# A change to a kernel

A Trainium2 kernel in raw Bass. Each change is traced through the code before it is run; then its result is given, and at the end why.

## The inputs

From the reference program:

~~~python
kernel_name = 'mk_flamingo_gated_d2_seqx_r4_afc3c6'
~~~

The reference program's inputs, by name, type and shape:

~~~text
x: float32 [32, 100, 256]
ctx_768: float32 [32, 361, 192]
mask_BxS2_bk0: bool [32, 361]
g_xattn: float32 [2]
g_ffn: float32 [2]
L0_xattn_Wq: float32 [256, 512]
L0_xattn_Wk: float32 [192, 512]
L0_xattn_Wv: float32 [192, 512]
L0_xattn_Wo: float32 [512, 256]
L0_xattn_bo: float32 [256]
L0_ffn_moe_router: float32 [256, 8]
L0_ffn_moe_w13: float32 [8, 256, 1024]
L0_ffn_moe_w2: float32 [8, 512, 256]
L1_xattn_ln_x_g: float32 [192]
L1_xattn_ln_x_b: float32 [192]
L1_xattn_ln_l_g: float32 [256]
L1_xattn_ln_l_b: float32 [256]
L1_xattn_qn_g: float32 [64]
L1_xattn_kn_g: float32 [64]
L1_xattn_Wq: float32 [256, 256]
L1_xattn_Wkv: float32 [512, 192]
L1_xattn_Wlkv: float32 [512, 256]
L1_xattn_Wo: float32 [256, 256]
L1_xattn_bo: float32 [256]
L1_ffn_Wg: float32 [16, 256]
L1_ffn_W1: float32 [16, 256, 256]
L1_ffn_b1: float32 [16, 256]
L1_ffn_W2: float32 [16, 256, 256]
L1_ffn_b2: float32 [16, 256]
L1_ffn_W3: float32 [16, 256, 256]
L1_ffn_b3: float32 [16, 256]
~~~

## The kernel

This version passes the check below. Parts that the changes do not touch are left out, as marked.

~~~python
from contextlib import ExitStack
import numpy as np
import concourse.bass as bass
from concourse import mybir
F32 = mybir.dt.float32
I32 = mybir.dt.int32
U32 = mybir.dt.uint32
U8 = mybir.dt.uint8
ALU = mybir.AluOpType
ACT = mybir.ActivationFunctionType
AX = mybir.AxisListType.X
B, N, D = 32, 100, 256
S, C = 361, 192
TOKENS = B * N
P = 128
SPARE = P
CH = 121
NCH = 3
SP = CH * NCH
# ... lines 20 to 26 stand in the diff
GROUPS, TOPG = 4, 2
ROUTE_SCALE = 2.5
LN_EPS = 1e-5
RMS_EPS = 1e-8
NEG = -1e30
def most_tiles(experts, top):
    return (TOKENS * top + experts * (P - 1)) // P
class Lane:
    def __init__(self, sem, events, step=1):
        self.sem, self.events, self.step = sem, list(events), step
        self.seen = 0
        assert len(set(self.events)) == len(self.events)
    def post(self, ins, event):
        assert self.events[self.seen % len(self.events)] == event, (self.sem, event, self.seen)
        self.seen += 1
        ins.then_inc(self.sem, self.step)
    def wait(self, eng, rnd, event):
        k = (self.events.index(event) + 1) * self.step
        value = rnd * (len(self.events) * self.step) + k
# ... lines 46 to 51 stand in the diff
    for engine, off, fn in steps:
        if engine == name:
# ... lines 54 to 67 left out
def build(nc, a, out):
    top = ExitStack()
    dram = {}
    for n, e, t in ((0, E0, most_tiles(E0, TOP0)), (1, E1, most_tiles(E1, TOP1))):
        rows = e * REGION + (t + 3) * P
        dram[f"table{n}"] = nc.dram_tensor(f"table{n}", (rows, 2), I32, kind="Internal").ap()
        dram[f"xn{n}"] = nc.dram_tensor(f"xn{n}", (TOKENS + SPARE, D), F32, kind="Internal").ap()
    dram["acc0"] = nc.dram_tensor("acc0", (TOKENS + SPARE, D), F32, kind="Internal").ap()
    dram["acc1"] = out
    def maker(stack):
        def sb(name, shape, dt=F32):
            return stack.enter_context(nc.sbuf_tensor(name, list(shape), dt))
        def ps(name, shape):
            return stack.enter_context(nc.psum_tensor(name, list(shape), F32))
        def lane(name, events, step=1):
            return Lane(stack.enter_context(nc.semaphore(name)), events, step)
        return sb, ps, lane
    with top:
        sb, ps, lane = maker(top)
        c = dict(
            settled=top.enter_context(nc.semaphore("settled")),
            ident=sb("ident", [P, P]), before=sb("before", [N, N]), ones=sb("ones", [N, N]),
# ... lines 90 to 95 left out
            wq1=sb("wq1", [P, 2, I1]), wkv1=sb("wkv1", [CK, 2, 2 * I1]), wlkv1=sb("wlkv1", [P, 2, 2 * I1]),
# ... lines 97 to 123 left out
def setup(nc, maker, a, dram, c):
    stack = ExitStack()
    with stack:
        sb, ps, lane = maker(stack)
# ... lines 128 to 132 left out
        st = lane("setup_stores", ["s"], 16)
        w_ready = c["w_ready"]
        with nc.Block() as block:
# ... lines 136 to 179 left out
                dve.post(v.tensor_tensor(c["qk_s"][:, :], c["qk_g"][:, 0:1], c["qk_g"][:, 1:2], ALU.mult), "c1")
                dve.wait(v, 0, "c1")
                v.tensor_scalar(c["qk_s"][:, :], c["qk_s"][:, :], DH ** -0.5, None, ALU.mult)
# ... lines 183 to 186 left out
            def _(s):
                pool.wait(s, 0, "i")
                for n in range(2):
# ... lines 190 to 196 left out
                    s.dma_start(dram[f"xn{n}"][TOKENS:TOKENS + SPARE], zero[:, :]).then_inc(st.sem, 16)
                    s.dma_start(dram[f"acc{n}"][TOKENS:TOKENS + SPARE], zero[:, :]).then_inc(st.sem, 16)
                    st.seen += 2
                s.wait_ge(w_ready.sem, 16 * c["w_loads"])
                act.post(s.activation(c["tg"][:, :], c["gates"][:, :], ACT.Tanh), "tg")
                s.wait_ge(st.sem, 16 * st.seen)
def attention(nc, maker, a, dram, c, layer):
    L0 = layer == 0
# ... lines 205 to 211 stand in the diff
    table, acc, xn_rows = dram[f"table{layer}"], dram[f"acc{layer}"], dram[f"xn{layer}"]
    ident, neghalf = c["ident"], c["neghalf"]
    L = str(layer)
    stack = ExitStack()
    with stack:
        sb, ps, lane = maker(stack)
        psS = ps("psS" + L, [P, 2, 512])
        psT = ps("psT" + L, [P, 2, 512])
        psO = ps("psO" + L, [P, 512])
# ... lines 221 to 223 left out
        xb = sb("xb" + L, [N, 2, D])
        st = sb("st" + L, [N, 6])
        mv = sb("mv" + L, [N, 2])
        rstd = sb("rstd" + L, [N, 2])
        xn = sb("xn_a" + L, [N, 2, D])
# ... lines 229 to 240 stand in the diff
        st1 = sb("st1" + L, [N, 6])
        mv1 = sb("mv1" + L, [N, 2])
# ... lines 243 to 255 left out
        slot = sb("slot" + L, [N, 2, TOP1, 2], I32)
        slot_w = slot[:, :, :, 1].bitcast(F32)
# ... lines 258 to 275 stand in the diff
            gtop = sb("gtop", [N, 8])
            gidx = sb("gidx", [N, 8], U32)
# ... lines 278 to 280 left out
        ld_x = lane("ld_x" + L, ["x"], 16)
        ld_c = lane("ld_c" + L, ["c"] if L0 else ["c0", "c1", "m"], 16)
# ... lines 283 to 317 stand in the diff
                   "sum", "rcp", "w2", "w3"])
        Y_dve = lane("Y_dve" + L, ["x1", "stat", "mv", "xm"] + router + ["tok", "slot", "hit", "pos", "posi"])
        Y_act = lane("Y_act" + L, ["xt", "e"])
        Y_pool = lane("Y_pool" + L, ["ve", "rstd"])
        def bank(par, use):
            j = uses.index(use)
            before = (uses[j - 2], 0) if j >= 2 else (uses[j - 2 + len(uses)], 1)
            return psJ[:, (par * len(uses) + j) % 2, :], before
# ... lines 326 to 333 stand in the diff
                ready(v, b)
                dve.post(v.bn_stats(stt[:, :], src), stat)
                dve.wait(v, b, stat)
# ... lines 337 to 350 left out
        def p_bias(steps, off, par):
            def g0(g, b):
                ld_x.wait(g, b, "x")
                Y_dve.wait(g, b - 2, "x1")
                P_pool.post(g.tensor_tensor(xb[:, par, :], x[:, par, :], bo[:, :], ALU.add), "xb")
            steps.append(("pool", off, g0))
# ... lines 357 to 363 stand in the diff
            ph = bank(par, use)[0]
            def pe(t, b):
                ld_c.wait(t, b, "c")
                free_bank(t, b, par, use)
                for k in range(2):
                    mm = t.matmul(ph[:, 0:SP], c["wk0"][:, k, m * P:(m + 1) * P], cT[:, par, k, :], start=k == 0, stop=k == 1)
                P_pe.post(mm, use)
            def ac(s, b):
                P_pe.wait(s, b, use)
                P_act.post(s.activation(kT[:, par, m, :], ph[:, 0:SP], ACT.Copy), use)
            steps += [("pe", off, pe), ("act", off, ac)]
        def p_v0(steps, off, par, ch):
            use = f"v{ch}"
            ph = bank(par, use)[0]
            def pe(t, b):
                free_bank(t, b, par, use)
                for k in range(2):
                    mm = t.matmul(ph[0:CH, :], cT[:, par, k, ch * CH:(ch + 1) * CH], c["wv0"][:, k, :], start=k == 0, stop=k == 1)
                P_pe.post(mm, use)
            def dv(v, b):
# ... lines 384 to 393 stand in the diff
                P_pe.post(mm, "xt")
# ... lines 395 to 400 stand in the diff
                for m in range(pairs):
                    for k in range(2):
                        mm = t.matmul(pq[:, m * N:(m + 1) * N], c["wq0"][:, k, m * P:(m + 1) * P], xT[:, k, :],
                                      start=k == 0, stop=k == 1)
                P_pe.post(mm, "q")
            def dv(v, b):
                P_pe.wait(v, b, "q")
                for half in range(2):
                    r = slice(half * DH, (half + 1) * DH)
# ... lines 410 to 458 stand in the diff
                ph = bank(par, "lt")[0]
                for k in range(2):
                    ins = s.activation(lT[:, k, :], ph[:, k * N:(k + 1) * N], ACT.Identity,
                                       bias=c["lt_b"][:, k:k + 1], scale=c["lt_g"][:, k:k + 1])
                P_act.post(ins, "lt")
# ... lines 464 to 470 stand in the diff
                        mm = t.transpose(ph[0:CK, j * CH:(j + 1) * CH], cn[:, par, j, k * CK:(k + 1) * CK], ident[0:CH, 0:CH])
                    P_pe.post(mm, f"ct{k}")
                def ac(s, b, k=k):
                    P_pe.wait(s, b, f"ct{k}")
                    ph = bank(par, f"ct{k}")[0]
                    P_act.post(s.activation(cTn[:, k, :], ph[0:CK, 0:SP], ACT.Identity,
# ... lines 477 to 554 stand in the diff
                if L0:
                    X_act.wait(t, b if p else b - 1, f"e{(hh - 2) % heads}")
                else:
                    X_dve.wait(t, b if p else b - 1, f"a{(hh - 2) % heads}")
                X_pe.post(t.matmul(psS[0:N, h, 0:keys], qz[:, par, hh, :], kT[:, par, p, :], start=True, stop=True), f"s{hh}")
            q2 = (2 * p) % 4
            def dv(v, b):
                if L0:
                    X_pe.wait(v, b, f"s{2 * p + 1}")
# ... lines 564 to 570 stand in the diff
                    settle(v, c)
                    X_dve.post(v.tensor_tensor_reduce(prob[:, hh, :], psS[0:N, h, 0:keys], mb[:, par, :], 1.0, -3e38,
                                                      ALU.add, ALU.max, nm[:, hh:hh + 1]), f"a{hh}")
                X_dve.wait(v, b, f"a{2 * p + 1}")
                X_dve.post(v.tensor_scalar(nm[:, q2:q2 + 2], nm[:, q2:q2 + 2], -1.0, None, ALU.mult), f"m{p}")
            def ac(s, b, h):
                hh = 2 * p + h
# ... lines 578 to 584 stand in the diff
                X_act.post(s.activation(dst, src, ACT.Exp, bias=nm[:, q:q + 1], accum_out=rs[:, q:q + 1]), f"e{hh}")
# ... lines 586 to 590 left out
        def x_norm(steps, off, par, p):
            q2 = (2 * p) % 4
            def dv(v, b):
                X_act.wait(v, b, f"e{2 * p + 1}")
                X_dve.post(v.reciprocal(rc[:, q2:q2 + 2], rs[:, q2:q2 + 2]), f"r{p}")
            def po(g, b):
                X_dve.wait(g, b, f"r{p}")
                settle(g, c)
                for h in range(2):
                    q = q2 + h
                    X_pool.post(g.tensor_scalar(prob[:, q, :], prob[:, q, :], rc[:, q:q + 1], 1.0, ALU.mult, ALU.mult),
# ... lines 602 to 641 stand in the diff
                for half in range(2):
                    r = slice(half * DH, (half + 1) * DH)
                    ins = s.activation(oT[r, p, :], psO[r, half * N:(half + 1) * N], ACT.Copy)
                X_act.post(ins, f"o{p}")
            steps += [("pe", off, pe), ("act", off, ac)]
        def y_out(steps, off, par):
# ... lines 648 to 653 left out
            def dv(v, b):
                Y_pe.wait(v, b, "wo")
                P_pool.wait(v, b, "xb")
                st_x.wait(v, b - 2, "xm")
                Y_dve.post(v.scalar_tensor_tensor(x1[:, par, :], psY[0:N, 0:D], tg_x, xb[:, par, :], ALU.mult, ALU.add), "x1")
# ... lines 659 to 671 stand in the diff
                for k in range(2):
                    mm = t.transpose(psY[:, k * N:(k + 1) * N], xm[:, par, k * P:(k + 1) * P], ident[0:N, 0:N])
                Y_pe.post(mm, "xt")
            def ac(s, b):
                Y_pe.wait(s, b, "xt")
                Y_act.post(s.activation(xmT[:, :, :], psY[:, 0:2 * N].rearrange("p (k n) -> p k n", k=2), ACT.Copy), "xt")
            steps += [("pe", off, pe), ("act", off, ac)]
        def y_route(steps, off, par):
            def pe(t, b):
                Y_act.wait(t, b, "xt")
                for k in range(2):
                    mm = t.matmul(psY[0:N, 0:experts_n], xmT[:, k, :], wr[:, k, :], start=k == 0, stop=k == 1)
                Y_pe.post(mm, "lg")
# ... lines 685 to 734 left out
                seq(v, b, v.tensor_reduce(tmp[:, 0:1], top_v[:, 0:topk], AX, ALU.add), "sum")
# ... lines 736 to 744 left out
        def y_dispatch(steps, off, par):
            def pe(t, b):
                Y_dve.wait(t, b, "cho")
                t.matmul(psY[0:N, 0:experts_n], c["before"][:, :], chosen[:, 0:experts_n], start=True, stop=True)
                Y_pe.post(t.matmul(psY[0:N, 2 * E1:2 * E1 + experts_n], c["ones"][:, :], chosen[:, 0:experts_n],
                                   start=True, stop=True, skip_group_check=True), "rk")
            def dv(v, b):
# ... lines 752 to 764 left out
                Y_dve.wait(v, b, "pos")
                Y_dve.post(v.tensor_copy(pos[:, par, 0:topk], pos_f[:, 0:topk]), "posi")
            def po(g, b):
                Y_dve.wait(g, b, "posi")
                st_s.wait(g, b - 1, f"k{topk - 1}")
                settle(g, c)
                for k in range(topk):
# ... lines 772 to 836 stand in the diff
        with nc.Block() as block:
# ... lines 838 to 876 stand in the diff
                v.memset(prob[:, :, :], 0.0)
                for e in range(experts_n):
                    v.memset(c["base"][:, e:e + 1], float(e * REGION))
                if L0:
                    v.memset(cT[:, :, :, :], 0.0)
# ... lines 882 to 891 stand in the diff
            def _(t):
                init.wait(t, 0, "i")
                rounds("pe", t)
            @block.gpsimd
            def _(g):
# ... lines 897 to 904 stand in the diff
    E, topk, F = (E0, TOP0, F0) if L0 else (E1, TOP1, F1)
    NT = most_tiles(E, topk)
    table, acc, xn_rows = dram[f"table{layer}"], dram[f"acc{layer}"], dram[f"xn{layer}"]
    ident = c["ident"]
# ... lines 909 to 911 left out
    KF = F // P
# ... lines 913 to 916 left out
        sb, ps, lane = maker(stack)
# ... lines 918 to 1084 left out
        def rounds(name, eng):
            run_rounds(name, eng, prologue(), iteration, epilogue(), NT, 4, head, 0)
# ... lines 1087 to 1117 left out
                seq(v.scalar_tensor_tensor(tf[:, 1, :], tf[:, 0, :], float(REGION), tf[:, 2, :], ALU.mult, ALU.add), "row")
# ... lines 1119 to 1169 left out
    args = {n: nc.dram_tensor(f"in_{n}", v.shape, _mybir.dt.from_np(v.dtype), kind="ExternalInput").ap()
            for n, v in laid.items()}
# ... lines 1172 to 1175 left out
~~~

## The check

Each version is built for the chip and then run in the instruction-level simulator with its race detector on. The run must end, and the outputs must be finite and agree with the reference within bounds. A version can fail by a data race, a semaphore race, a deadlock, NaN or inf, wrong values, a read of memory that it has not written, or a refusal by the build. The simulator fills memory that was never written with NaN and refuses most reads of bytes that still belong to an earlier tile. The race detector takes semaphore waits and drains, with what follows from them, as order. Queue order serves between TensorE's matmuls and transposes, except in the row-tile case below; on another engine it does not order a compute instruction's write after an earlier compute instruction's read, whatever the distance. It also counts as data races, when nothing orders them, two engines on one PSUM bank and 32-partition quadrant, reads included; two matmuls from different row tiles of one tiling mode into one bank and quadrant; and two Pool instructions in which different Q7 cores both read or both write the same 16 partitions, the cores being counted from each operand's start partition. A wait on an engine's compute instruction covers its earlier compute instructions. Most reads of SBUF or PSUM bytes last written under another tensor's name are refused, padding included.

## Change 1, to the kernel above

~~~diff
--- before.py
+++ after.py
@@ -20,7 +20,7 @@
 CK = 96
 H0, H1, DH = 8, 4, 64
 I0, I1 = H0 * DH, H1 * DH
-K1 = SP + N
+K1 = SP + CH
 REGION = TOKENS
 E0, TOP0, F0 = 8, 2, 512
 E1, TOP1, F1 = 16, 4, 256
@@ -46,6 +46,14 @@
         if isinstance(value, int) and value <= 0:
             return
         eng.wait_ge(self.sem, value)
+class Group:
+    def __init__(self, lanes):
+        self.lanes = lanes
+        self.of = {e: l for l in lanes for e in l.events}
+    def post(self, ins, event):
+        self.of[event].post(ins, event)
+    def wait(self, eng, rnd, event):
+        self.of[event].wait(eng, rnd, event)
 def settle(eng, c):
     eng.sem_inc(c["settled"], 1)
 def emit(steps, name, eng, base):
@@ -205,7 +213,7 @@
     heads = H0 if L0 else H1
     pairs = heads // 2
     keys = SP if L0 else K1
-    chunks = [CH] * NCH if L0 else [CH] * NCH + [N]
+    nch = NCH if L0 else NCH + 1
     experts_n, topk = (E0, TOP0) if L0 else (E1, TOP1)
     tg_x, tg_f = c["tg"][0:N, layer:layer + 1], c["tg"][0:N, 2 + layer:3 + layer]
     wo, wr, bo = c[f"wo{layer}"], c[f"wr{layer}"], c[f"bo{layer}"]
@@ -229,12 +237,16 @@
         xT = sb("xT" + L, [P, 2, N])
         qz = sb("qz" + L, [P, 2, heads, N])
         kT = sb("kT" + L, [P, 2, pairs, keys])
-        vv = sb("vv" + L, [CH, 2, len(chunks), heads * DH])
+        if L0:
+            vv = sb("vv0", [CH, 2, NCH, I0])
+        else:
+            kv = sb("kv", [CH, 2, NCH + 2, 2 * I1])
+            vv = kv[:, :, 0:nch, I1:2 * I1]
         prob = sb("prob" + L, [N, 4, keys])
         nm = sb("nm" + L, [N, 4])
         rs = sb("rs" + L, [N, 4])
         rc = sb("rc" + L, [N, 4])
-        pT = sb("pT" + L, [CH, 2, len(chunks), 2 * N])
+        pT = sb("pT" + L, [CH, 2, 2, nch, N])
         oT = sb("oT" + L, [P, pairs, N])
         x1 = sb("x1" + L, [N, 2, D])
         xm = sb("xm" + L, [N, 2, D])
@@ -258,18 +270,16 @@
         if L0:
             cT = sb("cT" + L, [CK, 2, 2, SP])
         else:
-            xl = sb("xl", [N, D])
+            cn = ctx = sb("ctx", [CH, 2, NCH, C])
+            xl = sb("xl", [N, 2, D])
             lT = xT
-            ctx = sb("ctx", [CH, 2, NCH, C])
             cst = sb("cst", [CH, NCH, 6])
             cmv = sb("cmv", [CH, NCH, 2])
             crs = sb("crs", [CH, 2, NCH])
-            cn = sb("cn", [CH, 2, NCH, C])
             cTn = sb("cTn", [CK, 2, SP])
-            sq = sb("sq", [CH, 2, I1])
-            ss = sb("ss", [CH, 5, H1])
-            rk = sb("rk", [CH, 5, H1])
-            kn = sb("kn", [CH, 2, I1])
+            sq = sb("sq", [CH, NCH + 2, I1])
+            ss = sb("ss", [CH, NCH + 2, H1])
+            rk = sb("rk", [CH, NCH + 2, H1])
             m8 = sb("m8", [N, 2, S], U8)
             mb = sb("mb", [N, 2, K1])
             gmax = sb("gmax", [N, 8])
@@ -283,35 +293,29 @@
         st_x = lane("st_x" + L, ["x1", "xm"], 16)
         st_s = lane("st_s" + L, ["k%d" % k for k in range(topk)], 16)
         init = lane("init" + L, ["i"])
-        evac_v = "act"
+        def group(name, *stages):
+            return Group([lane(f"{name}_{k}{L}", events) for k, events in enumerate(stages)])
+        each_pair, each_head = range(pairs), range(heads)
         if L0:
-            uses = ["k0", "k1", "k2", "k3", "v0", "v1", "v2", "xt", "q"]
+            N_dve, N_pool = lane("N_dve0", ["stat", "mv", "xn"]), lane("N_pool0", ["ve", "rstd"])
+            uses = ["xt", "k0", "k1", "q", "k2", "k3", "v0", "v1", "v2"]
             owner = dict(k0="act", k1="act", k2="act", k3="act", v0="dve", v1="dve", v2="dve", xt="act", q="dve")
-            P_dve = lane("P_dve" + L, ["stat", "mv", "xn", "v0", "v1", "v2", "q"])
-            P_act = lane("P_act" + L, ["k0", "k1", "k2", "k3", "xt"])
-            P_pool = lane("P_pool" + L, ["ve", "rstd", "xb"])
-            P_pe = lane("P_pe" + L, uses)
+            P_pool = lane("P_pool0", ["xb"])
         else:
-            uses = ["lt", "ct0", "ct1", "q", "kv0", "qt", "kv1", "kt0", "kv2", "kt1", "kv3", "kt2", "kt3"]
-            owner = {u: "dve" for u in uses} | dict(lt="act", ct0="act", ct1="act")
-            P_dve = lane("P_dve" + L, [
-                "stat", "mv", "xn", "stat2", "mv2", "xl", "cstat", "cmv", "cn",
-                "ssq", "q", "ss0", "kv0", "qt", "ss1", "kv1", "kt0", "ss2", "kv2", "kt1", "ss3", "kv3", "kt2", "kt3"])
-            P_act = lane("P_act" + L, ["lt", "ct0", "ct1", "sqq", "sq0", "v0", "sq1", "v1", "sq2", "v2", "sq3", "v3"])
-            P_pool = lane("P_pool" + L, ["ve", "rstd", "ve2", "rstd2", "cve", "crs", "mb", "xb"] +
-                          [f"{w}{j}" for j in "q0123" for w in ("ms", "rk")])
-            P_pe = lane("P_pe" + L, uses)
-        X_pe = lane("X_pe" + L, sum([[f"s{2 * p}", f"s{2 * p + 1}"] + ([f"o{p - 1}"] if p else []) +
-                                     [f"t{2 * p}", f"t{2 * p + 1}"] for p in range(pairs)], []) + [f"o{pairs - 1}"])
-        if L0:
-            X_dve = lane("X_dve" + L, sum([[f"m{p}", f"r{p}", f"t{2 * p}", f"t{2 * p + 1}"] for p in range(pairs)], []))
-        else:
-            X_dve = lane("X_dve" + L, sum([[f"a{2 * p}", f"a{2 * p + 1}", f"m{p}", f"r{p}", f"t{2 * p}", f"t{2 * p + 1}"]
-                                           for p in range(pairs)], []))
-        X_act = lane("X_act" + L, sum([[f"e{2 * p}", f"e{2 * p + 1}"] + ([f"o{p - 1}"] if p else []) +
-                                       ([f"t{2 * p}", f"t{2 * p + 1}"] if not L0 else [])
-                                       for p in range(pairs)], []) + [f"o{pairs - 1}"])
-        X_pool = lane("X_pool" + L, [f"n{h}" for h in range(heads)])
+            N_dve = lane("N_dve1", ["stat", "mv", "xn", "stat2", "mv2", "xl", "cstat", "cmv", "cn"])
+            N_pool = lane("N_pool1", ["ve", "rstd", "ve2", "rstd2", "cve", "crs", "mb"])
+            uses = ["lt", "ct0", "ct1", "q", "kv0", "kv1", "kv2", "kv3", "qt", "kt0", "kt1"]
+            owner = {u: "act" for u in uses} | dict(qt="dve")
+            P_pool = lane("P_pool1", ["ms", "rk", "xb"])
+        P_pe = lane("P_pe" + L, uses)
+        P_dve = lane("P_dve" + L, [u for u in uses if owner[u] == "dve"] if L0 else ["ss", "kn", "qt"])
+        acts = [u for u in uses if owner[u] == "act"]
+        P_act = lane("P_act" + L, acts if L0 else acts[:-2] + ["sq"] + acts[-2:])
+        X_pe = group("X_pe", [f"s{h}" for h in each_head], [f"t{p}" for p in each_pair], [f"o{p}" for p in each_pair])
+        X_dve = group("X_dve", sum([([] if L0 else [f"a{2 * p}", f"a{2 * p + 1}"]) + [f"m{p}"] for p in each_pair], []),
+                      [f"r{p}" for p in each_pair], [f"t{p}" for p in each_pair])
+        X_act = group("X_act", [f"e{h}" for h in each_head], [f"o{p}" for p in each_pair])
+        X_pool = lane("X_pool" + L, [f"n{h}" for h in each_head])
         Y_pe = lane("Y_pe" + L, ["wo", "xt", "lg", "rk"])
         router = (["lg", "top", "idx", "idf", "hot", "cho", "d", "w0", "w1", "w2", "w3"] if L0 else
                   ["s0", "s1", "gm", "gt", "gi", "gf", "gh", "go", "gk", "msk", "top", "idx", "idf", "hot", "cho",
@@ -326,8 +330,6 @@
         def free_bank(eng, b, par, use):
             prev, back = bank(par, use)[1]
             (P_act if owner[prev] == "act" else P_dve).wait(eng, b - back, prev)
-            if prev.startswith("kv"):
-                P_act.wait(eng, b - back, "v" + prev[2:])
         def layer_norm(add, src, dst, stt, mvt, rst, dve, pool, names, ready, free=None):
             stat, mvn, ve, rn, done = names
             def d1(v, b):
@@ -357,7 +359,7 @@
         def p_norm0(steps, off, par):
             def add(e, fn):
                 steps.append((e, off, fn))
-            layer_norm(add, x[:, par, :], xn[:, par, :], st, mv, rstd, P_dve, P_pool,
+            layer_norm(add, x[:, par, :], xn[:, par, :], st, mv, rstd, N_dve, N_pool,
                        ("stat", "mv", "ve", "rstd", "xn"), lambda v, b: ld_x.wait(v, b, "x"))
         def p_k0(steps, off, par, m):
             use = f"k{m}"
@@ -384,10 +386,10 @@
                 P_pe.wait(v, b, use)
                 P_dve.post(v.tensor_copy(vv[:, par, ch, :], ph[0:CH, :]), use)
             steps += [("pe", off, pe), ("dve", off, dv)]
-        def p_q0(steps, off, par):
-            ph, pq = bank(par, "xt")[0], bank(par, "q")[0]
+        def p_xt0(steps, off, par):
+            ph = bank(par, "xt")[0]
             def pe1(t, b):
-                P_dve.wait(t, b, "xn")
+                N_dve.wait(t, b, "xn")
                 free_bank(t, b, par, "xt")
                 for k in range(2):
                     mm = t.transpose(ph[:, k * N:(k + 1) * N], xn[:, par, k * P:(k + 1) * P], ident[0:N, 0:N])
@@ -395,6 +397,9 @@
             def ac(s, b):
                 P_pe.wait(s, b, "xt")
                 P_act.post(s.activation(xT[:, :, :], ph[:, 0:2 * N].rearrange("p (k n) -> p k n", k=2), ACT.Copy), "xt")
+            steps += [("pe", off, pe1), ("act", off, ac)]
+        def p_q0(steps, off, par):
+            pq = bank(par, "q")[0]
             def pe2(t, b):
                 P_act.wait(t, b, "xt")
                 free_bank(t, b, par, "q")
@@ -410,49 +415,47 @@
                     ins = v.tensor_scalar(qz[r, par, half:heads:2, :], pq[r, 0:pairs * N].rearrange("p (m n) -> p m n", m=pairs),
                                           DH ** -0.5, None, ALU.mult)
                 P_dve.post(ins, "q")
-            steps += [("pe", off, pe1), ("act", off, ac), ("pe", off, pe2), ("dve", off, dv)]
+            steps += [("pe", off, pe2), ("dve", off, dv)]
         def p_norm1(steps, off, par):
             def add(e, fn):
                 steps.append((e, off, fn))
-            layer_norm(add, x[:, par, :], xn[:, par, :], st, mv, rstd, P_dve, P_pool,
+            layer_norm(add, x[:, par, :], xn[:, par, :], st, mv, rstd, N_dve, N_pool,
                        ("stat", "mv", "ve", "rstd", "xn"), lambda v, b: ld_x.wait(v, b, "x"))
-            layer_norm(add, xn[:, par, :], xl[:, :], st, mv, rstd, P_dve, P_pool,
-                       ("stat2", "mv2", "ve2", "rstd2", "xl"), lambda v, b: P_dve.wait(v, b, "xn"),
-                       lambda v, b: P_pe.wait(v, b - 1, "lt"))
+            layer_norm(add, xn[:, par, :], xl[:, par, :], st, mv, rstd, N_dve, N_pool,
+                       ("stat2", "mv2", "ve2", "rstd2", "xl"), lambda v, b: N_dve.wait(v, b, "xn"))
             def d1(v, b):
                 ld_c.wait(v, b, "m")
                 for j in range(NCH):
                     ins = v.bn_stats(cst[:, j, :], ctx[:, par, j, :])
-                P_dve.post(ins, "cstat")
-                P_dve.wait(v, b, "cstat")
+                N_dve.post(ins, "cstat")
+                N_dve.wait(v, b, "cstat")
                 settle(v, c)
                 for j in range(NCH):
                     ins = v.bn_aggr(cmv[:, j, :], cst[:, j, :])
-                P_dve.post(ins, "cmv")
+                N_dve.post(ins, "cmv")
             def g1(g, b):
-                P_dve.wait(g, b, "cmv")
+                N_dve.wait(g, b, "cmv")
                 settle(g, c)
-                P_pool.post(g.tensor_scalar(crs[:, 0, :], cmv[:, :, 1], LN_EPS, 1.0, ALU.add, ALU.mult), "cve")
-                P_pool.wait(g, b, "cve")
-                P_pool.post(g.tensor_tensor(crs[:, 1, :], crs[:, 0, :], neghalf[0:CH, 0:NCH], ALU.pow), "crs")
+                N_pool.post(g.tensor_scalar(crs[:, 0, :], cmv[:, :, 1], LN_EPS, 1.0, ALU.add, ALU.mult), "cve")
+                N_pool.wait(g, b, "cve")
+                N_pool.post(g.tensor_tensor(crs[:, 1, :], crs[:, 0, :], neghalf[0:CH, 0:NCH], ALU.pow), "crs")
                 X_dve.wait(g, b - 2, f"a{heads - 1}")
                 settle(g, c)
-                P_pool.post(g.tensor_scalar(mb[:, par, 0:S], m8[:, par, :], -NEG, NEG, ALU.mult, ALU.add), "mb")
+                N_pool.post(g.tensor_scalar(mb[:, par, 0:S], m8[:, par, :], -NEG, NEG, ALU.mult, ALU.add), "mb")
             def d2(v, b):
-                P_pool.wait(v, b, "crs")
-                P_pe.wait(v, b - 2, "ct1")
+                N_pool.wait(v, b, "crs")
                 for j in range(NCH):
                     ins = v.tensor_scalar(cn[:, par, j, :], ctx[:, par, j, :], cmv[:, j, 0:1], crs[:, 1, j:j + 1],
                                           ALU.subtract, ALU.mult)
-                P_dve.post(ins, "cn")
+                N_dve.post(ins, "cn")
             add("dve", d1), add("pool", g1), add("dve", d2)
         def p_t1(steps, off, par):
             def pe(t, b):
-                P_dve.wait(t, b, "xl")
+                N_dve.wait(t, b, "xl")
                 free_bank(t, b, par, "lt")
                 ph = bank(par, "lt")[0]
                 for k in range(2):
-                    mm = t.transpose(ph[:, k * N:(k + 1) * N], xl[:, k * P:(k + 1) * P], ident[0:N, 0:N])
+                    mm = t.transpose(ph[:, k * N:(k + 1) * N], xl[:, par, k * P:(k + 1) * P], ident[0:N, 0:N])
                 P_pe.post(mm, "lt")
             def ac(s, b):
                 P_pe.wait(s, b, "lt")
@@ -464,7 +467,7 @@
             steps += [("pe", off, pe), ("act", off, ac)]
             for k in range(2):
                 def pe(t, b, k=k):
-                    P_dve.wait(t, b, "cn")
+                    N_dve.wait(t, b, "cn")
                     free_bank(t, b, par, f"ct{k}")
                     ph = bank(par, f"ct{k}")[0]
                     for j in range(NCH):
@@ -477,78 +480,81 @@
                                             bias=c["cx_b"][:, k:k + 1], scale=c["cx_g"][:, k:k + 1]), f"ct{k}")
                 steps += [("pe", off, pe), ("act", off, ac)]
         def p_qkv1(steps, off, par, j):
-            use = "q" if j == "q" else f"kv{j}"
+            use = "q" if j == nch else f"kv{j}"
             ph = bank(par, use)[0]
-            rows = N if j in ("q", 3) else CH
-            row = 4 if j == "q" else j
-            nbuf = 0 if j == "q" else (j + 1) % 2
+            latents = j >= NCH
+            rows, cols = N if latents else CH, I1 if j == nch else 2 * I1
+            wt = c["wq1"] if j == nch else c["wlkv1"] if latents else c["wkv1"]
             def pe(t, b):
                 free_bank(t, b, par, use)
-                P_act.wait(t, b, "lt" if j in ("q", 3) else "ct1")
+                P_act.wait(t, b, "lt" if latents else "ct1")
                 for k in range(2):
-                    if j == "q":
-                        mm = t.matmul(ph[0:rows, 0:I1], lT[:, k, :], c["wq1"][:, k, :], start=k == 0, stop=k == 1)
-                    elif j == 3:
-                        mm = t.matmul(ph[0:rows, :], lT[:, k, :], c["wlkv1"][:, k, :], start=k == 0, stop=k == 1)
-                    else:
-                        mm = t.matmul(ph[0:rows, :], cTn[:, k, j * CH:(j + 1) * CH], c["wkv1"][:, k, :], start=k == 0, stop=k == 1)
+                    lhs = lT[:, k, :] if latents else cTn[:, k, j * CH:(j + 1) * CH]
+                    mm = t.matmul(ph[0:rows, 0:cols], lhs, wt[:, k, :], start=k == 0, stop=k == 1)
                 P_pe.post(mm, use)
             def ac(s, b):
                 P_pe.wait(s, b, use)
-                if j in (1, 2, 3):
-                    P_dve.wait(s, b, {1: "ssq", 2: "ss0", 3: "ss1"}[j])
-                P_act.post(s.activation(sq[0:rows, nbuf, :], ph[0:rows, 0:I1], ACT.Square), f"sq{j}")
-                if j != "q":
-                    P_act.post(s.activation(vv[0:rows, par, j, :], ph[0:rows, I1:2 * I1], ACT.Copy), f"v{j}")
+                P_act.post(s.activation(kv[0:rows, par, j, 0:cols], ph[0:rows, 0:cols], ACT.Copy), use)
+            steps += [("pe", off, pe), ("act", off, ac)]
+        def p_rms(steps, off, par):
+            qk = kv[:, par, :, 0:I1]
+            last = "kv3"
+            def ac(s, b):
+                P_act.wait(s, b, last)
+                P_dve.wait(s, b - 1, "ss")
+                P_act.post(s.activation(sq[:, :, :], qk, ACT.Square), "sq")
             def d1(v, b):
-                P_act.wait(v, b, f"sq{j}")
-                P_dve.post(v.tensor_reduce(ss[0:rows, row, :], sq[0:rows, nbuf, :].rearrange("p (h d) -> p h d", h=H1),
-                                           AX, ALU.add), f"ss{j}")
+                P_act.wait(v, b, "sq")
+                P_dve.post(v.tensor_reduce(ss[:, :, :], sq[:, :, :].rearrange("p j (h d) -> p j h d", h=H1), AX, ALU.add), "ss")
             def g1(g, b):
-                P_dve.wait(g, b, f"ss{j}")
+                P_dve.wait(g, b, "ss")
                 settle(g, c)
-                P_pool.post(g.tensor_scalar(rk[0:rows, row, :], ss[0:rows, row, :], 1.0 / DH, RMS_EPS ** 2,
-                                            ALU.mult, ALU.max), f"ms{j}")
-                P_pool.wait(g, b, f"ms{j}")
-                P_pool.post(g.tensor_tensor(rk[0:rows, row, :], rk[0:rows, row, :], neghalf[0:rows, 0:H1], ALU.pow), f"rk{j}")
+                P_pool.post(g.tensor_scalar(rk[:, :, :], ss[:, :, :], 1.0 / DH, RMS_EPS ** 2, ALU.mult, ALU.max), "ms")
+                P_pool.wait(g, b, "ms")
+                P_pool.post(g.tensor_tensor(rk[:, :, :], rk[:, :, :], neghalf[0:CH, 0:1].unsqueeze(2).to_broadcast([CH, nch + 1, H1]),
+                                            ALU.pow), "rk")
             def d2(v, b):
-                P_pool.wait(v, b, f"rk{j}")
-                if j != "q":
-                    P_act.wait(v, b, f"v{j}")
-                P_pe.wait(v, b if j != "q" and j >= 1 else b - 1, {"q": "kt3", 0: "kt2", 1: "qt", 2: "kt0", 3: "kt1"}[j])
-                scale = rk[0:rows, row, :].unsqueeze(2).to_broadcast([rows, H1, DH])
-                P_dve.post(v.tensor_tensor(kn[0:rows, nbuf, :].rearrange("p (h d) -> p h d", h=H1),
-                                           ph[0:rows, 0:I1].rearrange("p (h d) -> p h d", h=H1), scale, ALU.mult), use)
-            steps += [("pe", off, pe), ("act", off, ac), ("dve", off, d1), ("pool", off, g1), ("dve", off, d2)]
-        def p_qkt1(steps, off, par, j):
-            use = "qt" if j == "q" else f"kt{j}"
-            ph = bank(par, use)[0]
-            rows = N if j in ("q", 3) else CH
-            nbuf = 0 if j == "q" else (j + 1) % 2
-            def pe(t, b):
-                P_dve.wait(t, b, "q" if j == "q" else f"kv{j}")
-                free_bank(t, b, par, use)
+                P_pool.wait(v, b, "rk")
+                rows = qk.rearrange("p j (h d) -> p j h d", h=H1)
+                scale = rk[:, :, :].unsqueeze(3).to_broadcast([CH, nch + 1, H1, DH])
+                P_dve.post(v.tensor_tensor(rows, rows, scale, ALU.mult), "kn")
+            steps += [("act", off, ac), ("dve", off, d1), ("pool", off, g1), ("dve", off, d2)]
+        def p_qkt1(steps, off, par):
+            def peq(t, b):
+                P_dve.wait(t, b, "kn")
+                free_bank(t, b, par, "qt")
+                ph = bank(par, "qt")[0]
                 for k in range(2):
-                    mm = t.transpose(ph[:, k * rows:(k + 1) * rows], kn[0:rows, nbuf, k * P:(k + 1) * P], ident[0:rows, 0:rows])
-                P_pe.post(mm, use)
-            def dv(v, b):
-                P_pe.wait(v, b, use)
-                src = ph[:, 0:2 * rows].rearrange("p (k n) -> p k n", k=2)
-                if j == "q":
-                    for half in range(2):
-                        r = slice(half * DH, (half + 1) * DH)
-                        ins = v.tensor_scalar(qz[r, par, half:heads:2, :], src[r], c["qk_s"][r, 0:1], None, ALU.mult)
-                else:
-                    ins = v.tensor_copy(kT[:, par, :, j * CH:j * CH + rows], src)
-                P_dve.post(ins, use)
-            steps += [("pe", off, pe), ("dve", off, dv)]
+                    mm = t.transpose(ph[:, k * N:(k + 1) * N], kv[0:N, par, nch, k * P:(k + 1) * P], ident[0:N, 0:N])
+                P_pe.post(mm, "qt")
+            def dvq(v, b):
+                P_pe.wait(v, b, "qt")
+                src = bank(par, "qt")[0][:, 0:2 * N].rearrange("p (k n) -> p k n", k=2)
+                for half in range(2):
+                    r = slice(half * DH, (half + 1) * DH)
+                    ins = v.tensor_scalar(qz[r, par, half:heads:2, :], src[r], c["qk_s"][r, 0:1], None, ALU.mult)
+                P_dve.post(ins, "qt")
+            steps += [("pe", off, peq), ("dve", off, dvq)]
+            for k in range(2):
+                def pe(t, b, k=k):
+                    free_bank(t, b, par, f"kt{k}")
+                    ph = bank(par, f"kt{k}")[0]
+                    for j in range(nch):
+                        mm = t.transpose(ph[:, j * CH:(j + 1) * CH], kv[:, par, j, k * P:(k + 1) * P], ident[0:CH, 0:CH])
+                    P_pe.post(mm, f"kt{k}")
+                def ac(s, b, k=k):
+                    P_pe.wait(s, b, f"kt{k}")
+                    P_act.post(s.activation(kT[:, par, k, :], bank(par, f"kt{k}")[0][:, 0:keys], ACT.Copy), f"kt{k}")
+                steps += [("pe", off, pe), ("act", off, ac)]
         def x_scores(steps, off, par, p):
             def pe(t, b, h):
                 if p == 0 and h == 0:
                     if L0:
                         P_dve.wait(t, b, "q")
                     else:
-                        P_dve.wait(t, b, "kt3")
+                        P_dve.wait(t, b, "qt")
+                if not L0 and h == 0:
+                    P_act.wait(t, b, f"kt{p}")
                 if L0:
                     P_act.wait(t, b, f"k{p}")
                 hh = 2 * p + h
@@ -564,7 +570,7 @@
                     X_dve.post(v.tensor_reduce(nm[:, q2:q2 + 2], psS[0:N, :, 0:S], AX, ALU.max, negate=True), f"m{p}")
                     return
                 if p == 0:
-                    P_pool.wait(v, b, "mb")
+                    N_pool.wait(v, b, "mb")
                 for h in range(2):
                     hh = 2 * p + h
                     X_pe.wait(v, b, f"s{hh}")
@@ -578,7 +584,7 @@
                 q = hh % 4
                 X_dve.wait(s, b, f"m{p}")
                 if L0:
-                    X_pe.wait(s, b if hh >= 4 else b - 1, f"t{(hh - 4) % heads}")
+                    X_pe.wait(s, b if hh >= 4 else b - 1, f"t{(hh - 4) % heads // 2}")
                     src, dst = psS[0:N, h, 0:S], prob[:, q, 0:S]
                 else:
                     src = dst = prob[:, q, :]
@@ -602,40 +608,32 @@
                                 f"n{2 * p + h}")
             steps += [("dve", off, dv), ("pool", off, po)]
         def x_transpose(steps, off, par, p):
-            for h in range(2):
-                hh = 2 * p + h
-                q = hh % 4
-                def pe(t, b, h=h, hh=hh, q=q):
-                    X_pool.wait(t, b, f"n{hh}")
-                    X_dve.wait(t, b if p else b - 1, f"t{(hh - 2) % heads}")
-                    if not L0:
-                        X_act.wait(t, b if p else b - 1, f"t{(hh - 2) % heads}")
-                    for j, rows in enumerate(chunks):
-                        mm = t.transpose(psT[0:rows, h, j * N:(j + 1) * N], prob[:, q, j * CH:j * CH + rows], ident[0:N, 0:N])
-                    X_pe.post(mm, f"t{hh}")
-                def dv(v, b, h=h, hh=hh):
-                    X_pe.wait(v, b, f"t{hh}")
-                    X_dve.post(v.tensor_copy(pT[:, p % 2, 0:NCH, h * N:(h + 1) * N],
-                                             psT[0:CH, h, 0:NCH * N].rearrange("p (j n) -> p j n", j=NCH)), f"t{hh}")
-                def ac(s, b, h=h, hh=hh):
-                    X_dve.wait(s, b, f"t{hh}")
-                    X_act.post(s.activation(pT[0:N, p % 2, NCH, h * N:(h + 1) * N], psT[0:N, h, NCH * N:(NCH + 1) * N],
-                                            ACT.Copy), f"t{hh}")
-                steps += [("pe", off, pe), ("dve", off, dv)] + ([] if L0 else [("act", off, ac)])
+            def pe(t, b):
+                for h in range(2):
+                    X_pool.wait(t, b, f"n{2 * p + h}")
+                    if h == 0:
+                        X_dve.wait(t, b if p else b - 1, f"t{(p - 1) % pairs}")
+                    for j in range(nch):
+                        mm = t.transpose(psT[0:CH, h, j * N:(j + 1) * N], prob[:, (2 * p + h) % 4, j * CH:(j + 1) * CH],
+                                         ident[0:N, 0:N])
+                X_pe.post(mm, f"t{p}")
+            def dv(v, b):
+                X_pe.wait(v, b, f"t{p}")
+                X_dve.post(v.tensor_copy(pT[:, p % 2, :, :, :], psT[0:CH, :, 0:nch * N].rearrange("p h (j n) -> p h j n", j=nch)),
+                           f"t{p}")
+            steps += [("pe", off, pe), ("dve", off, dv)]
         def x_values(steps, off, par, p):
             def pe(t, b):
-                X_dve.wait(t, b, f"t{2 * p + 1}")
-                if not L0:
-                    X_act.wait(t, b, f"t{2 * p + 1}")
+                X_dve.wait(t, b, f"t{p}")
                 if p == 0:
                     if L0:
                         P_dve.wait(t, b, "v2")
                     else:
-                        P_act.wait(t, b, "v3")
+                        P_act.wait(t, b, "kv3")
                 X_act.wait(t, b if p else b - 1, f"o{(p - 1) % pairs}")
-                for j, rows in enumerate(chunks):
-                    mm = t.matmul(psO[:, 0:2 * N], vv[0:rows, par, j, p * P:(p + 1) * P], pT[0:rows, p % 2, j, :],
-                                  start=j == 0, stop=j == len(chunks) - 1)
+                for j in range(nch):
+                    mm = t.matmul(psO[:, 0:2 * N], vv[:, par, j, p * P:(p + 1) * P], pT[:, p % 2, :, j, :],
+                                  start=j == 0, stop=j == nch - 1)
                 X_pe.post(mm, f"o{p}")
             def ac(s, b):
                 X_pe.wait(s, b, f"o{p}")
@@ -659,13 +657,16 @@
             steps += [("pe", off, pe), ("dve", off, dv)]
             layer_norm(lambda e, fn: steps.append((e, off, fn)), x1[:, par, :], xm[:, par, :], st1, mv1, rstd1, Y_dve, Y_pool,
                        ("stat", "mv", "ve", "rstd", "xm"), lambda v, b: Y_dve.wait(v, b, "x1"))
+        def y_store(steps, off, par):
             def store(s, b):
                 st_x.wait(s, b - 1, "xm")
                 Y_dve.wait(s, b, "x1")
+                settle(s, c)
                 s.dma_start(acc[0:TOKENS].rearrange("(b n) d -> b n d", n=N)[b], x1[:, par, :]).then_inc(st_x.sem, 16)
                 Y_dve.wait(s, b, "xm")
+                settle(s, c)
                 s.dma_start(xn_rows[0:TOKENS].rearrange("(b n) d -> b n d", n=N)[b], xm[:, par, :]).then_inc(st_x.sem, 16)
-            steps.append(("act", off, store))
+            steps.append(("sp", off, store))
         def y_transpose(steps, off, par):
             def pe(t, b):
                 Y_dve.wait(t, b, "xm")
@@ -772,65 +773,119 @@
                     g.indirect_dma_start(table, bass.IndirectOffsetOnAxis(pos[:, par, k:k + 1], 0), slot[:, par, k, :], None)\
                         .then_inc(st_s.sem, 16)
             steps += [("pe", off, pe), ("dve", off, dv), ("pool", off, po)]
+        def load_x(steps, off, par):
+            def sp(s, b):
+                P_pool.wait(s, b - 2, "xb")
+                N_dve.wait(s, b - 2, "xn")
+                ld_x.wait(s, b - 1, "x")
+                settle(s, c)
+                src = a["x"][b] if L0 else dram["acc0"][0:TOKENS].rearrange("(b n) d -> b n d", n=N)[b]
+                s.dma_start(x[:, par, :], src).then_inc(ld_x.sem, 16)
+            steps.append(("sp", off, sp))
+        def load_c(steps, off, par):
+            def sp(s, b):
+                if L0:
+                    P_pe.wait(s, b - 2, "v2")
+                    ld_c.wait(s, b - 1, "c")
+                    settle(s, c)
+                    s.dma_start(cT[:, par, :, 0:S], a["ctxT"][b].rearrange("(k p) s -> p k s", p=CK)).then_inc(ld_c.sem, 16)
+                    return
+                P_pe.wait(s, b - 2, "ct1")
+                settle(s, c)
+                N_pool.wait(s, b - 2, "mb")
+                ld_c.wait(s, b - 1, "m")
+                settle(s, c)
+                rows = a["ctx_768"][b]
+                s.dma_start(ctx[:, par, 0:2, :], rows[0:2 * CH].rearrange("(j p) c -> p j c", p=CH)).then_inc(ld_c.sem, 16)
+                s.dma_start(ctx[0:S - 2 * CH, par, 2, :], rows[2 * CH:S]).then_inc(ld_c.sem, 16)
+                s.dma_start(m8[:, par, :], a["mask"][b].partition_broadcast(N)).then_inc(ld_c.sem, 16)
+            steps.append(("sp", off, sp))
         def project(steps, off, par, part):
-            if L0:
-                {0: lambda: (p_k0(steps, off, par, 0), p_k0(steps, off, par, 1)),
-                 1: lambda: (p_norm0(steps, off, par), p_bias(steps, off, par), p_k0(steps, off, par, 2), p_k0(steps, off, par, 3)),
-                 2: lambda: (p_v0(steps, off, par, 0), p_v0(steps, off, par, 1)),
-                 3: lambda: p_v0(steps, off, par, 2),
-                 4: lambda: p_q0(steps, off, par)}[part]()
-            else:
-                {0: lambda: (p_bias(steps, off, par), p_t1(steps, off, par), p_qkv1(steps, off, par, "q"), p_qkv1(steps, off, par, 0)),
-                 1: lambda: (p_qkt1(steps, off, par, "q"), p_qkv1(steps, off, par, 1), p_qkt1(steps, off, par, 0),
-                             p_qkv1(steps, off, par, 2)),
-                 2: lambda: (p_qkt1(steps, off, par, 1), p_qkv1(steps, off, par, 3)),
-                 3: lambda: (p_qkt1(steps, off, par, 2), p_qkt1(steps, off, par, 3))}[part]()
+            for f, *args in ([[(p_xt0,), (p_k0, 0), (p_k0, 1)], [(p_q0,)], [(p_bias,), (p_k0, 2), (p_k0, 3), (p_v0, 0)],
+                              [(p_v0, 1), (p_v0, 2)]] if L0 else
+                             [[(p_t1,), (p_qkv1, nch)] + [(p_qkv1, j) for j in range(nch)] + [(p_rms,)],
+                              [(p_bias,), (p_qkt1,)]])[part]:
+                f(steps, off, par, *args)
+        p_norm = p_norm0 if L0 else p_norm1
         def prologue():
             steps = []
-            if not L0:
-                p_norm1(steps, 0, 0)
-            for part in range(5 if L0 else 4):
+            for b in range(3):
+                load_x(steps, b, b % 2)
+                load_c(steps, b, b % 2)
+            p_norm(steps, 0, 0)
+            for part in range(pairs):
                 project(steps, 0, 0, part)
-            if not L0:
-                p_norm1(steps, 1, 1)
+            x_scores(steps, 0, 0, 0)
+            p_norm(steps, 1, 1)
             return steps
         def iteration(i, par):
             par %= 2
-            nxt, prv = i is None or i + 1 < B, i is None or i > 0
-            nx2 = i is None or i + 2 < B
+            nxt, nx2, nx3 = (i is None or i + k < B for k in (1, 2, 3))
+            prv = i is None or i > 0
             steps = []
-            for p in range(pairs):
-                x_scores(steps, 0, par, p)
-                if p == 0 and prv:
-                    y_out(steps, -1, 1 - par)
-                if p:
-                    x_values(steps, 0, par, p - 1)
+            def last(fn):
+                if prv:
+                    fn(steps, -1, 1 - par)
+            def scores(p):
+                if p < pairs:
+                    x_scores(steps, 0, par, p)
+                elif nxt:
+                    x_scores(steps, 1, 1 - par, 0)
+            def values(p):
+                if p >= 0:
+                    x_values(steps, 0, par, p)
+                elif prv:
+                    x_values(steps, -1, 1 - par, pairs - 1)
+            if nx3:
+                load_x(steps, 3, 1 - par)
+            if L0:
+                for p in range(pairs):
+                    x_norm(steps, 0, par, p)
+                    if nxt:
+                        project(steps, 1, 1 - par, p)
+                    if p == 1:
+                        last(y_out)
+                    if p == 3:
+                        last(y_transpose)
+                    scores(p + 1)
+                    if p == 3:
+                        last(y_route)
+                    values(p - 1)
+                    x_transpose(steps, 0, par, p)
+                    if p == 2 and nx2:
+                        p_norm(steps, 2, par)
+                last(y_dispatch)
+            else:
+                x_norm(steps, 0, par, 0)
+                values(-1)
                 if nxt:
-                    project(steps, 1, 1 - par, p)
-                x_norm(steps, 0, par, p)
-                x_transpose(steps, 0, par, p)
-                if L0 and p == 2 and prv:
-                    y_transpose(steps, -1, 1 - par)
-                if L0 and p == 3 and prv:
-                    y_route(steps, -1, 1 - par)
-                if not L0 and p == 0 and prv:
-                    y_transpose(steps, -1, 1 - par)
-                if not L0 and p == 1 and prv:
-                    y_route(steps, -1, 1 - par)
-            if nxt:
-                project(steps, 1, 1 - par, pairs)
-            x_values(steps, 0, par, pairs - 1)
-            if not L0 and nxt:
-                project(steps, 1, 1 - par, 3)
-            if prv:
-                y_dispatch(steps, -1, 1 - par)
-            if not L0 and nx2:
-                p_norm1(steps, 2, par)
+                    project(steps, 1, 1 - par, 0)
+                scores(1)
+                x_transpose(steps, 0, par, 0)
+                last(y_out)
+                x_norm(steps, 0, par, 1)
+                values(0)
+                last(y_transpose)
+                if nxt:
+                    project(steps, 1, 1 - par, 1)
+                x_transpose(steps, 0, par, 1)
+                scores(2)
+                last(y_route)
+                if nx2:
+                    p_norm(steps, 2, par)
+                last(y_dispatch)
+            last(y_store)
+            if nx3:
+                load_c(steps, 3, 1 - par)
+            if i == B - 3:
+                steps.append(("sp", 0, lambda s, b: c.update({f"n_w{layer}": load_expert_weights(s, a, c, layer)})))
             return steps
         def epilogue():
             steps = []
-            for f in (y_out, y_transpose, y_route, y_dispatch):
-                f(steps, -1, (B - 1) % 2)
+            last = (B - 1) % 2
+            x_values(steps, -1, last, pairs - 1)
+            for f in (y_out, y_store, y_transpose, y_route, y_dispatch):
+                f(steps, -1, last)
             return steps
         def rounds(name, eng):
             run_rounds(name, eng, prologue(), iteration, epilogue(), B, 2, 3, 3)
@@ -838,39 +893,12 @@
             @block.sync
             def _(s):
                 init.wait(s, 0, "i")
-                def load(b, par):
-                    P_pool.wait(s, b - 2, "xb")
-                    P_dve.wait(s, b - 2, "xn")
-                    ld_x.wait(s, b - 1, "x")
-                    settle(s, c)
-                    src = a["x"][b] if L0 else dram["acc0"][0:TOKENS].rearrange("(b n) d -> b n d", n=N)[b]
-                    s.dma_start(x[:, par, :], src).then_inc(ld_x.sem, 16)
-                    if L0:
-                        P_pe.wait(s, b - 2, "v2")
-                        ld_c.wait(s, b - 1, "c")
-                        settle(s, c)
-                        s.dma_start(cT[:, par, :, 0:S], a["ctxT"][b].rearrange("(k p) s -> p k s", p=CK)).then_inc(ld_c.sem, 16)
-                    else:
-                        P_dve.wait(s, b - 2, "cn")
-                        settle(s, c)
-                        P_pool.wait(s, b - 2, "mb")
-                        ld_c.wait(s, b - 1, "m")
-                        settle(s, c)
-                        rows = a["ctx_768"][b]
-                        s.dma_start(ctx[:, par, 0:2, :], rows[0:2 * CH].rearrange("(j p) c -> p j c", p=CH)).then_inc(ld_c.sem, 16)
-                        s.dma_start(ctx[0:S - 2 * CH, par, 2, :], rows[2 * CH:S]).then_inc(ld_c.sem, 16)
-                        s.dma_start(m8[:, par, :], a["mask"][b].partition_broadcast(N)).then_inc(ld_c.sem, 16)
-                load(0, 0)
-                load(1, 1)
-                c[f"n_w{layer}"] = load_expert_weights(s, a, c, layer)
-                with s.Fori(2, B - 1, 2) as b:
-                    load(b, 0)
-                    load(b + 1, 1)
+                rounds("sp", s)
+                s.wait_ge(st_x.sem, B * 32)
             @block.scalar
             def _(s):
                 init.wait(s, 0, "i")
                 rounds("act", s)
-                s.wait_ge(st_x.sem, B * 32)
             @block.vector
             def _(v):
                 v.memset(qz[:, :, :, :], 0.0)
@@ -882,10 +910,11 @@
                 else:
                     v.memset(ctx[:, :, :, :], 0.0)
                     v.memset(mb[:, :, S:SP], NEG)
-                    v.memset(mb[:, :, SP:K1], 0.0)
+                    v.memset(mb[:, :, SP:SP + N], 0.0)
+                    v.memset(mb[:, :, SP + N:K1], NEG)
                     v.memset(gmax[:, :], -1.0)
                     v.tensor_scalar(c["token"][:, :], c["token"][:, :], float(-TOKENS), None, ALU.add)
-                init.post(v.memset(vv[:, :, :, :], 0.0), "i")
+                init.post(v.memset((vv if L0 else kv)[:, :, :, :], 0.0), "i")
                 init.wait(v, 0, "i")
                 rounds("dve", v)
             @block.tensor
@@ -897,8 +926,9 @@
                 init.wait(g, 0, "i")
                 rounds("pool", g)
                 g.wait_ge(st_s.sem, B * topk * 16)
-        for l in (P_dve, P_act, P_pool, P_pe, X_pe, X_dve, X_act, X_pool, Y_pe, Y_dve, Y_act, Y_pool):
-            assert l.seen % len(l.events) == 0
+        for l in (N_dve, N_pool, P_dve, P_act, P_pool, P_pe, X_pool, Y_pe, Y_dve, Y_act, Y_pool,
+                  *X_pe.lanes, *X_dve.lanes, *X_act.lanes):
+            assert l.seen % len(l.events) == 0, l.events
 def experts(nc, maker, a, dram, c, layer):
     L0 = layer == 0
     L = str(layer)
~~~

### Trace

1. Hunks in order.
- K1 goes from 463 to 484.
- `Group` wraps several lanes.
- `chunks` becomes `nch` (3 or 4).
- `kv` [121,2,5,512] replaces `vv` and `kn` in layer 1; `pT` is reshaped.
- `cn` aliases `ctx`, `xl` is doubled, and `sq`/`ss`/`rk` get 5 rows.
- Lanes are split into N, P and X groups, and `uses` is reordered.
- `free_bank` loses the v wait.
- q/k/v of layer 1 are evacuated whole by ACT, then q and k are normalised in place.
- Transposes go per pair, and stores and loads become "sp" steps.
- The iteration is re-pipelined, with scores for b+1 in iteration b.
- Mask and `kv` memsets change.

2. Lane order, since `post` asserts it.
- L0 projects xt,k0,k1 / q / k2,k3,v0 / v1,v2, which equals `uses`. P_act is xt,k0..k3 and P_dve is q,v0,v1,v2.
- L1 PE posts lt,ct0,ct1,q,kv0..kv3,qt,kt0,kt1.
- L1 P_act is `acts[:-2] + ["sq"] + acts[-2:]`, which gives lt,ct0,ct1,q,kv0..kv3,sq,kt0,kt1, as the steps post. P_dve is ss,kn,qt and P_pool is ms,rk,xb.
- X stage 0 in L1 is a0,a1,m0,a2,a3,m1. After the prologue's pair 0, each iteration posts pair 1, then pair 0 of b+1, and the last iteration omits the latter. Totals divide evenly.

3. psJ banks. L0 has 9 uses and L1 has 11, both odd. For L1, par 1, j=0 the bank is 11%2=1; its predecessor kt0 at par 0 is 9%2=1. For par 0, j=0 the bank is 0 and the predecessor is (11+9)%2=0. kt1 (j=10) waits for qt, which DVE owns; kt0 waits for kv3 on ACT. DVE no longer reads the kv banks, so dropping the v wait leaves no reader uncovered.

4. Padding: who writes rows 100..120 of `kv` chunks 3 and 4? `v.memset((vv if L0 else kv)[:, :, :, :], 0.0)` does, and ACT writes only `0:rows`. Square gives 0, ss is 0, max with 1e-16 then pow gives 1e8, and 0 times 1e8 is 0. The in-place product leaves zero for the next trip. `kT` columns 463..483 are zero and `mb` holds NEG there, so exp gives 0. psS needs 484 columns and kt needs 4*121=484, both at most 512.

5. `cn = ctx` in place: rows 119 and 120 of chunk 2 are not reloaded. They are zero with mean 0 and variance 0, so they stay zero. `bn_stats` is followed by a wait for "cstat" before the write. Reload of b+3 waits `P_pe.wait(s, b - 2, "ct1")`, i.e. ct1 of b+1, posted earlier in iteration b; PE had waited for "cn". The removed DVE wait is subsumed, because DVE waits for the load.

6. Does ACT overwrite `kv[1-par]` for b+1 while values of b-1 read it? `values(-1)` is issued on PE before `project(...,0)`, and ACT waits for the later P_pe event. The Trainium skill's TensorE page says matmuls complete in program order. Square's read of b-1 precedes kn, then qt on PE, so it is also ordered. `kn` itself waits rk, which waits ss, sq and kv3. `sq` reuse has `P_dve.wait(s, b - 1, "ss")`.

7. L1 scores for b+1 come early. DVE a0(b+1) writes nm[0] and prob[0], while PE's `X_dve` wait is only for a2(b). Is e0(b) done? `x_transpose(...,1)` precedes `scores(2)` on PE and waits n3, hence r and e3. s0(b+1) therefore follows e0..e3 and the transposes. rs and rc are ordered by the same chain. At the other site, a2(b) overwrites prob[2] after transpose 1 of b-1, earlier on PE.

8. L0 ring: e0(b+1) waits t{(0-4)%8//2}=t2 of b, issued at p=2; e4 waits t0(b). nm[0:2] of b+1 follows s0, which waits e6(b). rs[0:2] is guarded by m0(b+1), later on DVE than r2(b). rc[0:2] has readers n4 and n5, covered through t2.

9. psT, pT and oT. PE waits t{p-1} before refilling psT. DVE writes pT[p%2] after PE t{p}, behind values p-2. o0(b) writes oT after PE values(0), which stands behind wo(b-1) in both layers. kT and qz for b+1 go to 1-par, whose scores of b-1 precede the P_pe events waited on.

10. Operand shapes. The kn product has free dims [5,4,64], three free dimensions. The pT copy has [2,nch,100] on both sides. The moving operand `pT[:, p % 2, :, j, :]` has 2x100=200 elements against `psO[:, 0:2 * N]`; the counts match. `neghalf` broadcasts [121,1,1] to [121,5,4]. On Pool all operands are in SBUF.

11. Sync queue, deadlock question. In iteration b it runs load_x(b+3), waiting xb(b+1); y_store(b-1); load_c(b+3), waiting ct1 or v2 of b+1. xb(b+1) waits x1(b-1), and that waits store xm(b-3), issued in iteration b-2. In L0 `last(y_out)` at p=1 precedes p_bias in part 2; in L1 y_out also precedes part 1. p_norm(b+2) needs loads issued at b-1. No cycle appears.

12. Edges: the call `B, 2, 3, 3` suggests a head of 0..2 and a tail of 29..31, with 26 batches between. `i == B - 3` is 29, in that tail. `run_rounds` itself is left out. The final `s.wait_ge(st_x.sem, B * 32)` moved with the stores; 32*32=1024 matches two stores of 16 per batch.

13. N scratch in L1: stat2 waits "xn" before reusing st and mv. The pool refill of rstd follows mv2, posted after xn. mb of b+2 waits a3(b), posted in scores(1) of the same iteration, ahead of p_norm. xl[par] of b+2 was last read by lt(b), long since observed.

14. Space: kv grows 12 KiB over vv, sq 3 KiB and xl 1 KiB; kn and cn free about 6.5 KiB. That nets near 10 KiB per partition, and the total cannot be formed from printed lines.

15. Weighing: no fault was followed to a failure. The riskiest new access is a0(b+1) writing prob[0] and nm[0] one iteration early, closed by `X_pool.wait(t, b, f"n{2 * p + h}")` in the PE transpose queued ahead of it. Residual doubt lies in unseen space and in the builder's treatment of broadcast shapes. The forecast is a pass.

Verdict before the run: it passes the check (chance of passing: 77 in 100).

### Result

The version passed the check.

## Why change 1 passed

A near version deadlocked:

~~~text
DeadlockException: Deadlock detected!
simulate(): machine quiescent with 19 timeline(s) still parked — deadlock:
  core 0 I-5177: parked on SemWait { wait: SyncWait { sync_type: semaphore, id: 156, ant_name: Some("P_pool1"), wait_mode: sem_ge_imm, wait_value: Some(7), wait_reg: None }, receive_overhead_ns: 0 }
  core 0 I-5543: parked on SemWait { wait: SyncWait { sync_type: semaphore, id: 163, ant_name: Some("X_dve_01"), wait_mode: sem_ge_imm, wait_value: Some(12), wait_reg: None }, receive_overhead_ns: 8 }
[cut]
~~~

From that version to this one:

~~~diff
--- before.py
+++ after.py
@@ -307,5 +307,5 @@
             uses = ["lt", "ct0", "ct1", "q", "kv0", "kv1", "kv2", "kv3", "qt", "kt0", "kt1"]
             owner = {u: "act" for u in uses} | dict(qt="dve")
-            P_pool = lane("P_pool1", ["xb", "ms", "rk"])
+            P_pool = lane("P_pool1", ["ms", "rk", "xb"])
         P_pe = lane("P_pe" + L, uses)
         P_dve = lane("P_dve" + L, [u for u in uses if owner[u] == "dve"] if L0 else ["ss", "kn", "qt"])
@@ -802,8 +802,8 @@
             steps.append(("sp", off, sp))
         def project(steps, off, par, part):
-            for f, *args in ([[(p_bias,), (p_xt0,), (p_k0, 0), (p_k0, 1)], [(p_q0,)], [(p_k0, 2), (p_k0, 3), (p_v0, 0)],
+            for f, *args in ([[(p_xt0,), (p_k0, 0), (p_k0, 1)], [(p_q0,)], [(p_bias,), (p_k0, 2), (p_k0, 3), (p_v0, 0)],
                               [(p_v0, 1), (p_v0, 2)]] if L0 else
-                             [[(p_bias,), (p_t1,), (p_qkv1, nch)] + [(p_qkv1, j) for j in range(nch)] + [(p_rms,)],
-                              [(p_qkt1,)]])[part]:
+                             [[(p_t1,), (p_qkv1, nch)] + [(p_qkv1, j) for j in range(nch)] + [(p_rms,)],
+                              [(p_bias,), (p_qkt1,)]])[part]:
                 f(steps, off, par, *args)
         p_norm = p_norm0 if L0 else p_norm1
~~~

The riskiest place is the Pool queue around `xb` in layer 1. `p_bias` for batch b+1 waits `Y_dve.wait(g, b - 2, "x1")`, which is `x1` of b-1. DVE produces that in `last(y_out)`, issued after `project(steps, 1, 1 - par, 0)`.

The near version put `p_bias` in part 0, ahead of `p_rms`. Pool then held `xb` before `ms` and `rk`. DVE's `kn` waited for `rk`, and `x1` stood behind `kn` on DVE. The cycle is `xb` → `x1` → `kn` → `rk` → `xb`. It first binds at b+1 = 2, since earlier `x1` waits have values of at most 0.

The message fits. With lane `["xb", "ms", "rk"]`, `P_pool1` ≥ 7 is `xb` of batch 2 (2·3+1), likely `load_x` of batch 4. `X_dve_01` ≥ 12 is `m1` of batch 1 (6+6), whose DVE step lies behind `kn`; the waiter is likely ACT's exp.

Here `[(p_bias,), (p_qkt1,)]` places `xb` in part 1, after `y_out`, and the lane becomes `["ms", "rk", "xb"]`. The rule comes from the code: each engine runs its steps in list order, so no wait may need work queued behind its own dependents.

On a chip. No chip run of this version is shown, and a pass in the simulator leaves that open.

The trace in hindsight. The forecast was right. Step 11 decided it: "in L1 y_out also precedes part 1" is the order that keeps `xb` behind `x1`. It did not follow the `kn`–`rk` link that makes the order necessary, so "No cycle appears" rested on part of the chain. Step 1 misstates one size: only `sq` grows to 5 rows, since `ss` and `rk` already had 5. Step 12 rested on the left-out `run_rounds`, and step 13's `rstd` order partly on left-out lines of `layer_norm`. The pass settles step 14's open space total and step 10's broadcast operands for the build and simulator.

To carry over. When steps of several batches are re-interleaved on in-order engine queues, follow each cross-batch wait such as `xb` on `x1` through everything queued ahead of its producer, and check that none of it needs work queued behind the waiter.
